# A change to a kernel

A Trainium2 kernel in raw Bass. Each change is traced through the code before it is run; then its result is given, and at the end why.

## The reference

~~~python
import numpy as np
import jax
import jax.numpy as jnp
def _softmax(x, axis=-1):
    return jax.nn.softmax(x, axis=axis)
def _gelu(x):
    return jax.nn.gelu(x, approximate=True)
def _silu(x):
    return jax.nn.silu(x)
def _sigmoid(x):
    return jax.nn.sigmoid(x)
def _layernorm(x, axis=-1, eps=1e-05):
    m = jnp.mean(x, axis=axis, keepdims=True)
    v = jnp.var(x, axis=axis, keepdims=True)
    return (x - m) / jnp.sqrt(v + eps)
def _scatter_add(tgt, idx, src, axis=0):
    return tgt.at[idx].add(src)
def _segment_sum(src, seg, n):
    return jax.ops.segment_sum(src, seg, n)
kernel_name = 'mk_recurrent_d1_jaxref_r8_71ec90'
def setup_inputs(seed: int=0):
    np.random.seed(seed)
    _w = jnp.asarray
    def _L0_attn_setup():
        import jax, jax.numpy as jnp
        import numpy as np
        DIM = 128
        DIM_INNER = 256
        B, S = (4, 512)
        def heinsen_associative_scan_log(log_coeffs, log_values):
            a_star = jnp.cumsum(log_coeffs, axis=1)
            log_h0_plus_b_star = jax.lax.cumlogsumexp(log_values - a_star, axis=1)
            return jnp.exp(a_star + log_h0_plus_b_star)
        key = jax.random.key(seed)
        k1, k2, k3 = jax.random.split(key, 3)
        x = jax.random.normal(k1, (B, S, DIM), dtype=jnp.float32)
        W_hg = jax.random.normal(k2, (DIM, 2 * DIM_INNER), dtype=jnp.float32) / np.sqrt(DIM)
        W_out = jax.random.normal(k3, (DIM_INNER, DIM), dtype=jnp.float32) / np.sqrt(DIM_INNER)
        return {'x': x, 'W_hg': W_hg, 'W_out': W_out}
    _L0_attn_in = _L0_attn_setup()
    def _L0_ffn_setup():
        import jax, jax.numpy as jnp
        import numpy as np
        B, S, D = (2, 256, 128)
        E, K, F = (16, 2, 64)
        FS = 128
        key = jax.random.key(seed)
        ks = jax.random.split(key, 8)
        def w(k, shape, fan_in):
            return jax.random.normal(k, shape, jnp.float32) / np.sqrt(fan_in).astype(np.float32)
        return {'x': jax.random.normal(ks[0], (B, S, D), jnp.float32), 'Wr': w(ks[1], (D, E), D), 'Wg': w(ks[2], (E, D, F), D), 'Wu': w(ks[3], (E, D, F), D), 'Wd': w(ks[4], (E, F, D), F), 'Sg': w(ks[5], (D, FS), D), 'Su': w(ks[6], (D, FS), D), 'Sd': w(ks[7], (FS, D), FS)}
    _L0_ffn_in = _L0_ffn_setup()
    _d = {'L0_attn_x': _L0_attn_in['x'], 'L0_attn_W_hg': _L0_attn_in['W_hg'], 'L0_attn_W_out': _L0_attn_in['W_out'], 'L0_ffn_Wr': _L0_ffn_in['Wr'], 'L0_ffn_Wg': _L0_ffn_in['Wg'], 'L0_ffn_Wu': _L0_ffn_in['Wu'], 'L0_ffn_Wd': _L0_ffn_in['Wd'], 'L0_ffn_Sg': _L0_ffn_in['Sg'], 'L0_ffn_Su': _L0_ffn_in['Su'], 'L0_ffn_Sd': _L0_ffn_in['Sd']}
    _x0 = _d['L0_attn_x']
    _d['L0_attn_x'] = jax.random.normal(jax.random.fold_in(jax.random.key(seed), 1), (32, 256, 128), dtype=_x0.dtype)
    del _x0
    return _d
def reference(L0_attn_x, L0_attn_W_hg, L0_attn_W_out, L0_ffn_Wr, L0_ffn_Wg, L0_ffn_Wu, L0_ffn_Wd, L0_ffn_Sg, L0_ffn_Su, L0_ffn_Sd):
    def _L0_attn_ref(x, W_hg, W_out):
        import jax, jax.numpy as jnp
        import numpy as np
        DIM = 128
        DIM_INNER = 256
        B, S = (4, 512)
        def heinsen_associative_scan_log(log_coeffs, log_values):
            a_star = jnp.cumsum(log_coeffs, axis=1)
            log_h0_plus_b_star = jax.lax.cumlogsumexp(log_values - a_star, axis=1)
            return jnp.exp(a_star + log_h0_plus_b_star)
        hg = jnp.einsum('bsd,de->bse', x, W_hg)
        hidden, gate = jnp.split(hg, 2, axis=-1)
        log_z = jax.nn.log_sigmoid(gate)
        log_coeffs = -jax.nn.softplus(gate)
        hidden_log = jnp.log(jax.nn.relu(hidden) + 0.5)
        log_values = hidden_log + log_z
        h = heinsen_associative_scan_log(log_coeffs, log_values)
        out = jnp.einsum('bse,ed->bsd', h, W_out)
        return out
    def _L0_ffn_ref(x, Wr, Wg, Wu, Wd, Sg, Su, Sd):
        import jax, jax.numpy as jnp
        import numpy as np
        B, S, D = (2, 256, 128)
        E, K, F = (16, 2, 64)
        FS = 128
        b, s, d = x.shape
        T = b * s
        xf = x.reshape(T, d)
        shared = jax.nn.silu(xf @ Sg) * (xf @ Su) @ Sd
        probs = jax.nn.softmax(xf @ Wr, axis=-1)
        topk_p, topk_i = jax.lax.top_k(probs, K)
        n_exp = Wr.shape[1]
        cw = jnp.zeros((T, n_exp), x.dtype).at[jnp.arange(T)[:, None], topk_i].add(topk_p)
        def step(acc, ew):
            wg, wu, wd, c = ew
            y = jax.nn.silu(xf @ wg) * (xf @ wu) @ wd
            return (acc + y * c[:, None], None)
        routed, _ = jax.lax.scan(step, jnp.zeros_like(xf), (Wg, Wu, Wd, cw.T))
        return (routed + shared).reshape(b, s, d)
    x = L0_attn_x
    xn = _layernorm(x, axis=-1)
    s = _L0_attn_ref(xn, L0_attn_W_hg, L0_attn_W_out)
    g = _silu(_L0_ffn_ref(xn, L0_ffn_Wr, L0_ffn_Wg, L0_ffn_Wu, L0_ffn_Wd, L0_ffn_Sg, L0_ffn_Su, L0_ffn_Sd))
    x = x + s * g
    return x
_drawn_inputs = setup_inputs
def setup_inputs(seed=0):
    import zlib
    import numpy as np
    out = dict(_drawn_inputs(seed))
    spreads = {}
    factors = {}
    for name, (base, spread) in spreads.items():
        noise = np.random.default_rng([zlib.crc32(name.encode()), seed]).standard_normal(out[name].shape)
        drawn = base * np.exp(spread * noise) if base else spread * noise
        out[name] = jnp.asarray(drawn.astype(out[name].dtype))
    for name, factor in factors.items():
        out[name] = (out[name] * factor).astype(out[name].dtype)
    return out
~~~

## The kernel

This version passes the check below. Parts that the changes do not touch are left out, as marked.

~~~python
from contextlib import ExitStack
import concourse.bass as bass
from concourse import mybir
F32 = mybir.dt.float32
BF16 = mybir.dt.bfloat16
U32 = mybir.dt.uint32
I32 = mybir.dt.int32
ALU = mybir.AluOpType
ACT = mybir.ActivationFunctionType
AX = mybir.AxisListType
P = 128
CT = 512
TT = CT // P
NH = 2
NUP = 6
BLOCK = 4
FIRST = 10
HEAD = 3
XN = 2
NS = 6
# ... lines 21 to 26 stand in the diff
FREE_CHUNKS = 4
BIG = 3.0e38
def gf4_mul(a, b):
    a1, a0, b1, b0 = a >> 1, a & 1, b >> 1, b & 1
    return ((a1 & b0 ^ a0 & b1 ^ a1 & b1) << 1) | (a0 & b0 ^ a1 & b1)
def line_members(line):
    if line >= 16:
        return [4 * (line - 16) + y for y in range(4)]
    return [4 * x + (gf4_mul(line >> 2, x) ^ (line & 3)) for x in range(4)]
# ... lines 36 to 49 left out
LINES = 20
LINE = 6 * P
X, S_OUT, SHARED = slice(0, P), slice(P, 2 * P), slice(2 * P, 3 * P)
W4 = 3 * P
TOKEN = W4 + BLOCK
RSTD = TOKEN + 2
NBIAS = TOKEN + 3
ROW = W4 + 8
def recurrent_moe_block(nc, x, W_front, W_tail, W_lines, out, S, E, F):
    T, D = x.shape
    NCH = T // CT
    NT = NCH * TT
    assert D == P and E == 16 and BLOCK * F == 2 * P and CT == 2 * S and NCH == 16
    CHUNKS = [range(0, FIRST), range(FIRST, NCH)]
    TILES = [range(c.start * TT, c.stop * TT) for c in CHUNKS]
    SLOTS = (T + LINES * P) // P
    PAIRS0 = FULL_TILES // 2
    USED = SLOTS - 1
    WIDTHS = [2] * ((USED - SINGLES) // 2) + [1] * SINGLES
    PAIRS = len(WIDTHS)
    assert sum(WIDTHS) == USED
    def width(n):
        return WIDTHS[n]
# ... lines 73 to 79 stand in the diff
    slots = nc.dram_tensor("slots", (SLOTS * P, ROW), F32, kind="Internal").ap()
    with ExitStack() as ctx:
        def sb(name, shape, dt=F32):
            return ctx.enter_context(nc.sbuf_tensor(name, shape, dt))
        def sem(name):
            return ctx.enter_context(nc.semaphore(name))
        w_front = sb("w_front", [P, E + 4 * P + 2 * P])
# ... lines 87 to 90 left out
        rev = sb("rev", [P, E])
        iota4 = sb("iota4", [P, BLOCK], U32)
        iota_k = sb("iota_k", [P, LINES], U32)
        tile_row = sb("tile_row", [P, 1])
        line_row = sb("line_row", [P, LINES])
# ... lines 96 to 99 left out
        arena = sb("arena", [P, OWN_LINES * LINE + NT * ROW])
        w_lines = arena[:, 0:LINES * LINE]
        xrow = arena[:, OWN_LINES * LINE:].rearrange("p (t w) -> p t w", w=ROW)
        at = OWN_LINES * LINE + FREE_CHUNKS * TT * ROW
        assert LINES * LINE <= at
        def carve(cols):
            nonlocal at
            at += cols
            assert at <= OWN_LINES * LINE + len(TILES[0]) * ROW
# ... lines 109 to 122 left out
        def after_scans(cols):
            nonlocal late
# ... lines 125 to 133 left out
        TB = max(b - a for a, b in BATCHES)
        TG = max(len(t) for t in TILES)
        lg = sb("lg", [P, NT, E])
        m0 = sb("m0", [P, NT])
# ... lines 138 to 144 stand in the diff
        esum = sb("esum", [P, TG])
        eq4 = sb("eq4", [P, 2, TG, BLOCK])
        oh = [sb(f"oh{g}", [P, LINES, len(t) + 1], BF16) for g, t in enumerate(TILES)]
        cum = [sb(f"cum{g}", [P, LINES, len(t) + 1], BF16) for g, t in enumerate(TILES)]
        carry = [sb(f"carry{g}", [P, LINES, len(t) + 1], BF16) for g, t in enumerate(TILES)]
        cnt = sb("cnt", [P, LINES], U32)
        full = sb("full", [P, LINES], U32)
        rem = sb("rem", [P, LINES], U32)
        onesk = sb("onesk", [P, LINES])
        ends = sb("ends", [P, 3, LINES])
        room = sb("room", [P, LINES])
# ... lines 156 to 164 stand in the diff
        le = sb("le", [P, 3, LINES])
        tk = sb("tk", [P, 3])
        toff = sb("toff", [P, 2], I32)
        psum = lambda name, shape: ctx.enter_context(nc.psum_tensor(name, shape, F32))
        p_u = psum("p_u", [P, 4, CT])
        p_xt, p_s, p_sh, p_lg = psum("p_xt", [P, CT]), psum("p_s", [P, CT]), psum("p_sh", [P, CT]), psum("p_lg", [P, CT])
        s_wfront, s_wtail, s_lines = sem("w_front_landed"), sem("w_tail_landed"), sem("line_weights_landed")
# ... lines 172 to 174 left out
        s_xin = [sem(f"x_landed{k}") for k in range(NCH)]
        s_stat, s_mv, s_ve, s_rstd, s_nb, s_norm = (sem("bn_stats_done"), sem("mean_var_ready"), sem("var_eps_ready"),
                                                    sem("rstd_ready"), sem("bias_ready"), sem("normalised"))
        s_xt, s_xTe, s_lg, s_lgc = sem("xT_in_psum"), sem("xT_ready"), sem("logits_in_psum"), sem("logits_copied")
# ... lines 179 to 184 left out
        s_step = sem("routing_step")
        s_shf, s_exp, s_w4 = sem("shifted_ready"), sem("exp_done"), sem("block_weights_ready")
        s_cum, s_pref, s_pos, s_toff = sem("key_counts_ready"), sem("prefix_in_psum"), sem("positions_ready"), sem("tile_keys_ready")
        s_pread, s_p01, s_spot = sem("prefix_read"), sem("probabilities_ready"), sem("spots_marked")
        s_disp = [sem(f"rows_dispatched{k}") for k in range(WINDOW)]
        s_xg = [sem(f"slot_rows_landed{k}") for k in range(RX)]
        s_xs, s_xst, s_xsTe, s_gu, s_sil, s_hg, s_hw = (sem("slots_normalised"), sem("slot_xT_in_psum"), sem("slot_xT_ready"),
# ... lines 192 to 198 left out
        OFF_HG, OFF_S = E, E + 4 * P
        UPS = [OFF_HG + 2 * P, OFF_HG, OFF_HG + 3 * P, OFF_HG + P, OFF_S, OFF_S + P]
        LATE_PARTS = FREE_CHUNKS
        LATE = (LINES - OWN_LINES) // LATE_PARTS
        assert WINDOW == TT and LATE * LINE * LATE_PARTS <= FREE_CHUNKS * TT * ROW and LATE * LINE <= TT * ROW
        BLANK_BY_DVE = 6
        WARM = 5
        blank = arena[:, 0:SLOTS // 4 * ROW].rearrange("p (n w) -> p n w", w=ROW)
# ... lines 207 to 213 stand in the diff
        def _(sp):
            def load_x(c):
                sp.dma_start(xrow[:, c * TT:(c + 1) * TT, X], x_tiles[c]).then_inc(s_xin[c], 16)
            def load_slots(n):
                if n == 0:
                    for k in range(WINDOW):
                        sp.wait_ge(s_disp[k], 16 * (len(TILES[0]) // WINDOW))
# ... lines 221 to 226 stand in the diff
                rows = slots[first_tile(n) * P:(first_tile(n) + m) * P]
                sp.dma_start(xg[:, n % RX, 0:m], rows.rearrange("(h p) w -> p h w", p=P)).then_inc(s_xg[n % RX], 16)
            sp.dma_start(xrow[:, 0:TT // 2, X], x_tiles[0][:, 0:TT // 2]).then_inc(s_xin[0], 16)
            for c in range(1, NCH):
                load_x(c)
            sp.wait_ge(s_blank, 3)
            for q in range(4):
                rows = slots[q * SLOTS * P // 4:(q + 1) * SLOTS * P // 4]
                sp.dma_start(rows.rearrange("(p n) w -> p (n w)", p=P), arena[:, 0:SLOTS // 4 * ROW]).then_inc(s_init, 16)
            sp.wait_ge(s_init, 64)
            half = OWN_LINES // 2 * LINE
            for k in range(2):
                sp.dma_start(w_lines[:, k * half:(k + 1) * half], W_lines[:, k * half:(k + 1) * half]).then_inc(s_lines, 16)
# ... lines 240 to 247 stand in the diff
                sp.wait_ge(s_out[k], 16 * sum(width(n) for n in range(k, PAIRS, RX)))
        @block.gpsimd
        def _(pool):
# ... lines 251 to 260 left out
            def rstd_first(c):
# ... lines 262 to 264 left out
                nc.gpsimd.tensor_tensor(var_eps[:, :], meanvar[:, c, :, 1], eps[:, :], ALU.add).then_inc(s_ve, 1)
                pool.wait_ge(s_ve, c + 1)
                nc.gpsimd.tensor_tensor(xrow[:, c * TT:(c + 1) * TT, RSTD], var_eps[:, :], minus_half[:, :], ALU.pow)\
                  .then_inc(s_rstd, 1)
            def rstd_of(c):
# ... lines 270 to 273 left out
                nc.gpsimd.tensor_tensor(var_eps[:, :], meanvar[:, k, :, 1], eps[:, :], ALU.add).then_inc(s_ve, 1)
                nc.gpsimd.tensor_tensor(minus_mean[:, :], meanvar[:, k, :, 0], minus_one[:, :], ALU.mult).then_inc(s_ve, 1)
                pool.wait_ge(s_ve, HEAD + 2 * (c - HEAD + 1))
                nc.gpsimd.tensor_tensor(xrow[:, c * TT:(c + 1) * TT, RSTD], var_eps[:, :], minus_half[:, :], ALU.pow)\
                  .then_inc(s_rstd, 1)
                pool.wait_ge(s_rstd, c + 1)
                rows = xrow[:, c * TT:(c + 1) * TT]
                nc.gpsimd.tensor_tensor(rows[:, :, NBIAS], minus_mean[:, :], rows[:, :, RSTD], ALU.mult).then_inc(s_nb, 1)
            nc.gpsimd.memset(ones[:, :], 1.0).then_inc(s_const, 1)
            nc.gpsimd.iota(rev[:, :], [[-1, E]], base=E, channel_multiplier=0,
                           allow_small_or_imprecise_dtypes=True).then_inc(s_const, 1)
            nc.gpsimd.iota(iota4[:, :], [[1, BLOCK]], base=0, channel_multiplier=0).then_inc(s_const, 1)
            nc.gpsimd.iota(iota_k[:, :], [[1, LINES]], base=0, channel_multiplier=0).then_inc(s_const, 1)
            nc.gpsimd.iota(tile_row[:, :], [[0, 1]], base=0, channel_multiplier=P,
                           allow_small_or_imprecise_dtypes=True).then_inc(s_const, 1)
            nc.gpsimd.iota(line_row[:, :], [[P, LINES]], base=0, channel_multiplier=0,
# ... lines 290 to 303 left out
            nc.gpsimd.iota(xrow[:, :, TOKEN:TOKEN + 2].bitcast(U32), [[P, NT], [0, 2]], base=0, channel_multiplier=1)\
# ... lines 305 to 308 left out
            nc.gpsimd.iota(blank[:, :, TOKEN:].bitcast(U32), [[0, SLOTS // 4], [0, ROW - TOKEN]], base=T, channel_multiplier=0)\
              .then_inc(s_blank, 1)
            def dispatch(t):
                if t >= WINDOW:
                    pool.wait_ge(s_disp[t % WINDOW], 16 * (t // WINDOW))
                index = bass.IndirectOffsetOnAxis(pos[:, t:t + 1], 0)
                pool.indirect_dma_start(slots, index, xrow[:, t], None).then_inc(s_disp[t % WINDOW], 16)
            def store_out(n):
                pool.wait_ge(s_o, n + 1)
                for h in range(width(n)):
# ... lines 319 to 335 stand in the diff
                for k, part in enumerate(PARTS[0]):
                    if t == part[0]:
                        pool.wait_ge(s_pos, k + 1)
# ... lines 339 to 345 stand in the diff
                    if t - TILES[1].start == part[0]:
                        pool.wait_ge(s_pos, len(PARTS[0]) + k + 1)
                if t % TT == 0:
# ... lines 349 to 353 left out
        def _(act):
            act.dma_start(xrow[:, TT // 2:TT, X], x_tiles[0][:, TT // 2:]).then_inc(s_xin[0], 16)
# ... lines 356 to 359 left out
            def normalise(c):
# ... lines 361 to 365 left out
                for t in range(TT):
                    row = xrow[:, c * TT + t]
# ... lines 368 to 402 left out
            def exponentials(g):
                t = TILES[g]
                act.wait_ge(s_shf, g + 1)
                nc.scalar.activation(lg[:, t.start:t.stop], lg[:, t.start:t.stop], ACT.Exp)
                nc.scalar.activation(p01[:, 1, t.start:t.stop], p01[:, 1, t.start:t.stop], ACT.Exp).then_inc(s_exp, 1)
            def normalise_slots(n):
# ... lines 409 to 415 left out
                last.then_inc(s_xs, 1)
# ... lines 417 to 441 left out
            for i in range(NCH):
                rec_in(i, 0)
                for c in read(i)[:-1]:
                    copy_xT(c)
# ... lines 446 to 451 stand in the diff
                shared_silu(i)
                if 1 <= i < NCH - 1:
# ... lines 454 to 463 stand in the diff
            copy_down(NCH - 1)
            copy_slot_xT(1)
            for n in range(PAIRS):
# ... lines 467 to 480 left out
        def _(dve):
            steps = 0
            def ln_stats(c):
                k = c % NS
                dve.wait_ge(s_xin[c], 16 if c else 32)
                for t in range(TT):
                    last = nc.vector.bn_stats(stats[:, k, t], xrow[:, c * TT + t, X])
# ... lines 488 to 494 left out
            def normalise_first(c):
                rows = xrow[:, c * TT:(c + 1) * TT]
                dve.wait_ge(s_rstd, c + 1)
                nc.vector.scalar_tensor_tensor(out=rows[:, :, NBIAS], in0=meanvar[:, c, :, 0], scalar=-1.0,
                                               in1=rows[:, :, RSTD], op0=ALU.mult, op1=ALU.mult).then_inc(s_nb, 1)
# ... lines 500 to 507 left out
            def copy_logits(chunks):
                a, b = chunks[0], chunks[-1] + 1
                dve.wait_ge(s_lg, b)
                nc.vector.tensor_copy(lg[:, a * TT:b * TT].rearrange("p t e -> p (t e)"), p_lg[:, 0:(b - a) * TT * E])\
                  .then_inc(s_lgc, b - a)
            def rec_scan(c, j):
# ... lines 514 to 516 left out
                nc.vector.scalar_tensor_tensor(out=rec_v[:, j], in0=rec_v[:, j], scalar=0.5, in1=rec_z[:, j],
                                               op0=ALU.add, op1=ALU.mult).then_inc(s_v, 1)
# ... lines 519 to 533 left out
            def first_of(q, source, best, which):
# ... lines 535 to 542 left out
                nc.vector.tensor_tensor(eq[:, 0:n], eq[:, 0:n], revs, ALU.mult).then_inc(s_step, 1)
# ... lines 544 to 547 left out
            def route_top(q):
                nonlocal steps
                a, b = BATCHES[q]
                n = b - a
                revs = rev[:, :].rearrange("p (t e) -> p t e", t=1).to_broadcast([P, n, E])
                dve.wait_ge(s_lgc, b // TT)
                first_of(q, lg[:, a:b], m0, 0)
                nc.vector.tensor_tensor(eq[:, 0:n], revs, per_expert(r01[:, 0, a:b], n), ALU.is_equal).then_inc(s_step, 1)
                dve.wait_ge(s_step, steps + 1)
                nc.vector.scalar_tensor_tensor(out=lg2[:, 0:n], in0=eq[:, 0:n], scalar=-BIG, in1=lg[:, a:b],
                                               op0=ALU.mult, op1=ALU.add).then_inc(s_step, 1)
                steps += 2
                dve.wait_ge(s_step, steps)
            def route_second(q):
                a, b = BATCHES[q]
                first_of(q, lg2[:, 0:b - a], m1, 1)
            def route_keys(g):
# ... lines 565 to 570 left out
                nc.vector.tensor_scalar(i01[:, :, a:b], r01[:, :, a:b], -1.0, float(E), ALU.mult, ALU.add).then_inc(s_step, 1)
# ... lines 572 to 576 left out
                nc.vector.tensor_scalar(both, d, 4.0, 2.0, ALU.is_lt, ALU.mult).then_inc(s_step, 1)
# ... lines 578 to 582 left out
                nc.vector.tensor_tensor(place[:, :, a:b], i01[:, :, a:b],
                                        d.rearrange("p (k t) -> p k t", k=1).to_broadcast([P, 2, n]),
# ... lines 585 to 602 left out
            def shift_logits(g):
                t = TILES[g]
                a, b, n = t.start, t.stop, len(t)
                nc.vector.tensor_tensor(p01[:, 1, a:b], m1[:, a:b], m0[:, a:b], ALU.subtract)
                nc.vector.tensor_tensor(lg[:, a:b], lg[:, a:b], per_expert(m0[:, a:b], n), ALU.subtract).then_inc(s_shf, 1)
            def probabilities(g):
                nonlocal steps
                t = TILES[g]
                a, b, n = t.start, t.stop, len(t)
                if g:
                    dve.wait_ge(s_w4, g)
                fours = iota4[:, :].rearrange("p (k t w) -> p k t w", k=1, t=1).to_broadcast([P, 2, n, BLOCK])
                spots = place[:, :, a:b].rearrange("p k (t w) -> p k t w", w=1).to_broadcast([P, 2, n, BLOCK])
                nc.vector.tensor_tensor(eq4[:, :, 0:n], fours, spots, ALU.is_equal).then_inc(s_step, 1)
                dve.wait_ge(s_exp, g + 1)
                nc.vector.tensor_reduce(esum[:, 0:n], lg[:, a:b], AX.X, ALU.add).then_inc(s_step, 1)
                dve.wait_ge(s_step, steps + 2)
                nc.vector.reciprocal(p01[:, 0, a:b], esum[:, 0:n]).then_inc(s_step, 1)
# ... lines 621 to 626 stand in the diff
                a, b, n = t.start, t.stop, len(t)
                lines = iota_k[:, :].rearrange("p (l t) -> p l t", t=1).to_broadcast([P, LINES, n])
                keys = key[:, a:b].rearrange("p (l t) -> p l t", l=1).to_broadcast([P, LINES, n])
                nc.vector.tensor_tensor(oh[g][:, :, 1:n + 1], lines, keys, ALU.is_equal).then_inc(s_step, 1)
                steps += 1
                dve.wait_ge(s_step, steps)
                nc.vector.tensor_tensor_scan(cum[g][:, :, :].rearrange("p l t -> p (l t)"),
                                             carry[g][:, :, :].rearrange("p l t -> p (l t)"),
                                             oh[g][:, :, :].rearrange("p l t -> p (l t)"), 0.0, ALU.mult, ALU.add)\
                  .then_inc(s_cum, 1)
            def key_bases(g):
                nonlocal steps
                width = PARTS[g][0][1] - PARTS[g][0][0]
                counts = p_lg[:, LINES * width:LINES * (width + 1)]
                dve.wait_ge(s_pref, 1 if g == 0 else len(PARTS[0]) + 1)
                if g == 0:
                    nc.vector.tensor_scalar(cnt[:, :], counts, 0.0, None, ALU.add).then_inc(s_step, 1)
                    dve.wait_ge(s_step, steps + 1)
                    nc.vector.tensor_scalar(full[:, :], cnt[:, :], 7, 7, ALU.logical_shift_right, ALU.logical_shift_left)\
                      .then_inc(s_step, 1)
                    nc.vector.tensor_scalar(rem[:, :], cnt[:, :], P - 1, None, ALU.bitwise_and).then_inc(s_step, 1)
                    dve.wait_ge(s_step, steps + 3)
                    nc.vector.tensor_tensor_scan(ends[:, 0], onesk[:, :], full[:, :], 0.0, ALU.mult, ALU.add).then_inc(s_step, 1)
                    dve.wait_ge(s_step, steps + 4)
                    nc.vector.tensor_tensor(base[:, :], ends[:, 0], full[:, :], ALU.subtract).then_inc(s_step, 1)
                    nc.vector.tensor_scalar(fresh[:, :], line_row[:, :], ends[:, 0, LINES - 1:LINES], None, ALU.add)\
                      .then_inc(s_step, 1)
                    nc.vector.tensor_scalar(room[:, :], full[:, :], 0.0, None, ALU.add).then_inc(s_step, 1)
                    dve.wait_ge(s_step, steps + 7)
                    nc.vector.tensor_tensor(delta[:, :], fresh[:, :], ends[:, 0], ALU.subtract).then_inc(s_step, 1)
                    nc.vector.tensor_scalar(ends[:, 1], fresh[:, :], float(P), None, ALU.add).then_inc(s_step, 1)
                    steps += 9
                else:
                    nc.vector.scalar_tensor_tensor(out=cnt[:, :], in0=counts, scalar=float(P - 1), in1=rem[:, :],
                                                   op0=ALU.add, op1=ALU.add).then_inc(s_step, 1)
                    nc.vector.tensor_scalar(room[:, :], rem[:, :], -1.0, float(P), ALU.mult, ALU.add).then_inc(s_step, 1)
                    nc.vector.tensor_tensor(base[:, :], fresh[:, :], rem[:, :], ALU.add).then_inc(s_step, 1)
                    dve.wait_ge(s_step, steps + 3)
                    nc.vector.tensor_scalar(full[:, :], cnt[:, :], 7, 7, ALU.logical_shift_right, ALU.logical_shift_left)\
                      .then_inc(s_step, 1)
                    dve.wait_ge(s_step, steps + 4)
                    nc.vector.tensor_scalar(full[:, :], full[:, :], float(P), float(P), ALU.max, ALU.subtract).then_inc(s_step, 1)
                    dve.wait_ge(s_step, steps + 5)
                    nc.vector.tensor_tensor_scan(ends[:, 2], onesk[:, :], full[:, :], ends[:, 1, LINES - 1:LINES],
                                                 ALU.mult, ALU.add).then_inc(s_step, 1)
                    dve.wait_ge(s_step, steps + 6)
                    nc.vector.tensor_tensor(delta[:, :], ends[:, 2], full[:, :], ALU.subtract).then_inc(s_step, 1)
                    dve.wait_ge(s_step, steps + 7)
                    nc.vector.scalar_tensor_tensor(out=delta[:, :], in0=delta[:, :], scalar=float(-P), in1=fresh[:, :],
                                                   op0=ALU.add, op1=ALU.subtract).then_inc(s_step, 1)
                    steps += 8
                dve.wait_ge(s_step, steps)
            def tile_keys(g):
                nonlocal steps
                n = 3 if g else 1
                nc.vector.tensor_scalar(le[:, 0:n], ends[:, 0:n], tile_row[:, :], None, ALU.is_le).then_inc(s_step, 1)
                dve.wait_ge(s_step, steps + 1)
                nc.vector.tensor_reduce(tk[:, 0:1], le[:, 0:n].rearrange("p k l -> p (k l)"), AX.X, ALU.add).then_inc(s_step, 1)
                steps += 2
                dve.wait_ge(s_step, steps)
                if g:
                    for k in range(1, 3):
                        nc.vector.tensor_scalar(tk[:, k:k + 1], tk[:, 0:1], float(k * LINES), float(-LINES),
                                                ALU.is_ge, ALU.mult).then_inc(s_step, 1)
                    dve.wait_ge(s_step, steps + 2)
                    for k in range(1, 3):
                        nc.vector.tensor_tensor(tk[:, 0:1], tk[:, 0:1], tk[:, k:k + 1], ALU.add).then_inc(s_step, 1)
                        dve.wait_ge(s_step, steps + 2 + k)
                    steps += 4
                nc.vector.tensor_scalar(toff[:, g:g + 1], tk[:, 0:1], float(LINES - 1), float(LINE), ALU.min, ALU.mult)\
                  .then_inc(s_toff, 1)
            def positions(g, k):
                nonlocal steps
                a, b = PARTS[g][k]
                n, t0 = b - a, TILES[g].start
                dve.wait_ge(s_pref, (len(PARTS[0]) if g else 0) + k + 1)
                def per_tile(v):
                    return v[:, :].rearrange("p (l t) -> p l t", t=1).to_broadcast([P, LINES, n])
                prefix = p_lg[:, 0:LINES * n].rearrange("p (l t) -> p l t", l=LINES)
                rank, extra = ptmp[:, :, 0:n], moved[:, :, 0:n]
                nc.vector.tensor_tensor(extra, prefix, per_tile(room), ALU.subtract).then_inc(s_step, 1)
                nc.vector.tensor_tensor(rank, prefix, per_tile(base), ALU.add).then_inc(s_pread, 1)
                dve.wait_ge(s_step, steps + 1)
                nc.vector.scalar_tensor_tensor(out=extra, in0=extra, scalar=0.0, in1=per_tile(delta), op0=ALU.is_ge,
                                               op1=ALU.mult).then_inc(s_step, 1)
                dve.wait_ge(s_step, steps + 2)
                dve.wait_ge(s_pread, (len(PARTS[0]) if g else 0) + k + 1)
                nc.vector.tensor_tensor(rank, rank, extra, ALU.add).then_inc(s_step, 1)
                dve.wait_ge(s_step, steps + 3)
                nc.vector.tensor_tensor(rank, rank, oh[g][:, :, 1 + a:1 + b], ALU.mult).then_inc(s_step, 1)
                steps += 4
                dve.wait_ge(s_step, steps)
                nc.vector.tensor_reduce(pos[:, t0 + a:t0 + b], rank.rearrange("p l t -> p t l"), AX.X, ALU.max)\
                  .then_inc(s_pos, 1)
            def block_gated(n):
# ... lines 722 to 726 left out
                nc.vector.tensor_tensor(hg[:, 0:m], p_u[:, b:b + m, 2 * P:4 * P], sil[:, n % 2, 0:m], ALU.mult).then_inc(s_hg, 1)
            def block_weighted(n):
# ... lines 729 to 732 left out
                for h in range(width(n)):
                    weight = xg[:, n % RX, h, W4:W4 + BLOCK].rearrange("p (b f) -> p b f", f=1).to_broadcast([P, BLOCK, F])
                    last = nc.vector.tensor_tensor(hw[:, n % 2, h].rearrange("p (b f) -> p b f", b=BLOCK),
                                                   hg[:, h].rearrange("p (b f) -> p b f", b=BLOCK), weight, ALU.mult)
                last.then_inc(s_hw, 1)
            def add_shared(n):
# ... lines 739 to 741 left out
                nc.vector.tensor_tensor(shared, p_s[:, 0:m * P].rearrange("p (h d) -> p h d", h=m), shared, ALU.add)\
                  .then_inc(s_ffn, 1)
            def out_rows(n):
                dve.wait_ge(s_gate, n + 1)
                dve.wait_ge(s_xs, n + 1)
                rows = xg[:, n % RX, 0:width(n)]
                nc.vector.tensor_tensor(rows[:, :, SHARED], rows[:, :, SHARED], rows[:, :, S_OUT], ALU.mult).then_inc(s_sg, 1)
                dve.wait_ge(s_sg, n + 1)
                nc.vector.tensor_tensor(rows[:, :, X], rows[:, :, X], rows[:, :, SHARED], ALU.add).then_inc(s_o, 1)
# ... lines 751 to 756 left out
            normalise_first(1)
            ln_stats(HEAD)
            normalise_first(2)
# ... lines 760 to 780 stand in the diff
                if i == 13:
                    key_bases(1)
                for c in STATS.get(i, []):
# ... lines 784 to 789 left out
                rec_scan(i, 1)
                if i == 0:
                    ln_stats(HEAD + 2)
# ... lines 793 to 812 stand in the diff
                    add_shared(n - 2)
                block_weighted(n)
                if n >= 2:
# ... lines 816 to 821 left out
        def _(pe):
# ... lines 823 to 829 left out
            def logits(chunks):
                first = chunks[0]
                pe.wait_ge(s_xTe, chunks[-1] + 1)
# ... lines 833 to 839 stand in the diff
                        last = nc.tensor.matmul(p_lg[:, at:at + E], xT[:, c % XB, t * P:(t + 1) * P], w_front[:, 0:E],
                                                start=True, stop=True)
                last.then_inc(s_lg, len(chunks))
            def up(c, q):
# ... lines 844 to 859 left out
            def rec_down(c):
                pe.wait_ge(s_scan, NH * (c + 1))
                if c == 0:
                    pe.wait_ge(s_wtail, 16)
                if c >= 1:
                    pe.wait_ge(s_se, c)
                for t in range(TT):
                    for j in range(NH):
                        last = nc.tensor.matmul(p_s[:, t * P:(t + 1) * P], rec_h[:, c % 2, j, t * P:(t + 1) * P],
                                                w_tail[:, j * P:(j + 1) * P], start=j == 0, stop=j == NH - 1)
                last.then_inc(s_ds, 1)
            def shared_down(c):
                pe.wait_ge(s_gated, c + 1)
                if c >= 1:
                    pe.wait_ge(s_she, c)
                for t in range(TT):
                    last = nc.tensor.matmul(p_sh[:, t * P:(t + 1) * P], prod[:, c % 2, t * P:(t + 1) * P],
                                            w_tail[:, NH * P:], start=True, stop=True)
                last.then_inc(s_dsh, 1)
            def prefix(g, k):
                a, b = PARTS[g][k]
                n, total = b - a, len(TILES[g])
# ... lines 882 to 888 stand in the diff
                nc.tensor.matmul(target, tri[:, :], oh[g][:, :, 1 + a:1 + b], start=True, stop=False)
                last = nc.tensor.matmul(target, ones[:, :], cum[g][:, :, a:b], start=False, stop=True)
                if k == 0:
                    last = nc.tensor.matmul(p_lg[:, LINES * n:LINES * (n + 1)], ones[:, :],
                                            cum[g][:, :, total:total + 1], start=True, stop=True)
                last.then_inc(s_pref, 1)
            def slot_transpose(n):
                pe.wait_ge(s_xs, n + 1)
                if n == 0:
                    pe.wait_ge(s_xTe, NCH)
                else:
                    pe.wait_ge(s_xsTe, n)
                for h in range(width(n)):
                    last = nc.tensor.transpose(p_xt[:, h * P:(h + 1) * P], xs[:, n % 2, h], ident[:, :])
                last.then_inc(s_xst, 1)
            line_at = {}
            def load_keys(n):
                g = 0 if n < PAIRS0 else 1
                if n in (0, PAIRS0):
                    pe.wait_ge(s_toff, g + 1)
                for h in range(width(n)):
                    tile = first_tile(n) + h
                    line_at[tile] = nc.tensor.value_load(toff[tile:tile + 1, g:g + 1], min_val=0, max_val=(LINES - 1) * LINE)
# ... lines 912 to 918 stand in the diff
                    pe.wait_ge(s_gated, NCH)
                else:
                    pe.wait_ge(s_hg, n - 1)
                for h in range(width(n)):
                    last = nc.tensor.matmul(p_u[:, n % 2 * 2 + h], xsT[:, n % 2, h * P:(h + 1) * P],
                                            w_lines[:, bass.DynSlice(line_at[first_tile(n) + h], 4 * P)], start=True, stop=True)
                last.then_inc(s_gu, 1)
            def hidden_transpose(n):
                pe.wait_ge(s_hw, n + 1)
                if n == 0:
                    pe.wait_ge(s_she, NCH)
# ... lines 930 to 936 left out
            def slot_down(n):
                pe.wait_ge(s_hTe, n + 1)
                if n == 0:
                    pe.wait_ge(s_se, NCH)
                else:
                    pe.wait_ge(s_ffn, n)
                for h in range(width(n)):
                    at = line_at.pop(first_tile(n) + h)
                    for b in range(2):
                        last = nc.tensor.matmul(p_s[:, h * P:(h + 1) * P], hT[:, n % 2, 2 * h + b],
                                                w_lines[:, bass.DynSlice(at + (4 + b) * P, P)], start=b == 0, stop=b == 1)
# ... lines 948 to 953 left out
            for i in range(NCH):
                up(i, 0)
                if i == 13:
                    prefix(1, 0)
                up(i, 1)
                if i == 0:
                    logits([0])
# ... lines 961 to 964 left out
                if i >= 1:
                    rec_down(i - 1)
                    shared_down(i - 1)
                for c in read(i)[-1:]:
                    transpose_x(c)
                if i == 6:
                    prefix(0, 0)
                if i == 14:
                    prefix(1, 1)
                up(i, 4)
# ... lines 975 to 988 stand in the diff
            for n in range(1, PAIRS):
                if n + 1 < PAIRS:
                    slot_transpose(n + 1)
# ... lines 992 to 1001 left out
def kernel(**inputs):
# ... lines 1003 to 1009 left out
    E, _, F = given["L0_ffn_Wg"].shape
# ... lines 1011 to 1014 left out
    members = [line_members(k) for k in range(LINES)]
    laid_out = [
# ... lines 1017 to 1020 left out
        ("W_lines", _np.concatenate([part for m in members for part in (
# ... lines 1022 to 1033 left out
~~~

## The check

Each version is built for the chip and then run in the instruction-level simulator with its race detector on. The run must end, and the outputs must be finite and agree with the reference within bounds. A version can fail by a data race, a semaphore race, a deadlock, NaN or inf, wrong values, a read of memory that it has not written, or a refusal by the build. The simulator fills memory that was never written with NaN and refuses most reads of bytes that still belong to an earlier tile.

## Change 1, to the kernel above

~~~diff
--- before.py
+++ after.py
@@ -21,6 +21,7 @@
 XB = 8
 RX = 10
 SINGLES = 7
+AHEAD = 4
 WINDOW = 4
 FULL_TILES = 20
 OWN_LINES = 12
@@ -73,7 +74,7 @@
     def first_tile(n):
         return sum(WIDTHS[:n])
     assert SLOTS % 4 == 0 and FULL_TILES * P <= len(TILES[0]) * P - LINES * (P - 1)
-    BATCHES = [(0, 12), (12, 20), (20, 28), (28, 36), (36, 40), (40, 52), (52, 64)]
+    BATCHES = [(0, 20), (20, 36), (36, 40), (40, 64)]
     PARTS = [[(0, 8), (8, 24), (24, 40)], [(0, 12), (12, 24)]]
     x_tiles = x.rearrange("(c t p) d -> c p t d", p=P, t=TT)
     out_tiles = out.rearrange("(c t p) d -> c p t d", p=P, t=TT)
@@ -138,7 +139,6 @@
         m1 = sb("m1", [P, NT])
         r01 = sb("r01", [P, 2, NT])
         i01 = sb("i01", [P, 2, NT], U32)
-        k_a, k_b, k_c, k_d, k_e = (sb(f"k_{n}", [P, TG], U32) for n in "abcde")
         key = sb("key", [P, NT], U32)
         place = sb("place", [P, 2, NT], U32)
         p01 = sb("p01", [P, 2, NT])
@@ -156,9 +156,10 @@
         base = sb("base", [P, LINES])
         delta = sb("delta", [P, LINES])
         fresh = sb("fresh", [P, LINES])
-        TP = max(b - a for part in PARTS for a, b in part)
+        TP = max(max(b - a for part in PARTS for a, b in part), -(-TB * E // LINES))
         moved = sb("moved", [P, LINES, TP])
         ptmp = sb("ptmp", [P, LINES, TP])
+        k_a, k_b, k_c, k_d, k_e = (ptmp.rearrange("p l t -> p (l t)")[:, n * TG:(n + 1) * TG].bitcast(U32) for n in range(5))
         eq = moved.rearrange("p l t -> p (l t)")[:, 0:TB * E].rearrange("p (t e) -> p t e", e=E)
         lg2 = ptmp.rearrange("p l t -> p (l t)")[:, 0:TB * E].rearrange("p (t e) -> p t e", e=E)
         pos = sb("pos", [P, NT], U32)
@@ -207,7 +208,7 @@
         READ = {i: [2 * i + 1, 2 * i + 2] for i in range(6)} | {i: [i + 7] for i in range(6, NCH - 7)}
         EARLY_LOGITS = READ[5][-1] + 1
         LATE_LOGITS = list(range(EARLY_LOGITS, NCH))
-        STATS = {1: [6, 7], 2: [8, 9], 3: [10, 11, 12], 4: [13, 14], 5: [15]}
+        STATS = {1: [6, 7, 8, 9], 2: [10], 3: [11, 12, 13, 14], 4: [15]}
         def read(i):
             return READ.get(i, [])
         @block.sync
@@ -221,6 +222,8 @@
                 if n == PAIRS0:
                     for k in range(WINDOW):
                         sp.wait_ge(s_disp[k], 16 * (NT // WINDOW))
+                if AHEAD <= n < PAIRS0:
+                    sp.wait_ge(s_xs, n - AHEAD + 1)
                 if n >= RX:
                     sp.wait_ge(s_out[n % RX], 16 * sum(width(k) for k in range(n % RX, n, RX)))
                 m = width(n)
@@ -240,8 +243,12 @@
             for k in range(LATE_PARTS):
                 for j in range(WINDOW):
                     sp.wait_ge(s_disp[j], 16 * (k + 1))
-                part = slice((OWN_LINES + k * LATE) * LINE, (OWN_LINES + (k + 1) * LATE) * LINE)
-                sp.dma_start(w_lines[:, part], W_lines[:, part]).then_inc(s_lines, 16)
+                for line in range(OWN_LINES + k * LATE, OWN_LINES + (k + 1) * LATE):
+                    if line % LATE:
+                        for j in range(WINDOW // 2):
+                            sp.wait_ge(s_disp[j], 16 * (k + 2))
+                    part = slice(line * LINE, (line + 1) * LINE)
+                    sp.dma_start(w_lines[:, part], W_lines[:, part]).then_inc(s_lines, 16)
             for n in range(PAIRS):
                 load_slots(n)
             for k in range(RX):
@@ -319,17 +326,16 @@
                     index = bass.IndirectOffsetOnAxis(xg[:, n % RX, h, TOKEN:TOKEN + 1].bitcast(U32), 0)
                     pool.indirect_dma_start(out, index, xg[:, n % RX, h, X], None, bounds_check=T - 1, oob_is_err=False)\
                         .then_inc(s_out[n % RX], 16)
-            def block_weights(g):
-                t = TILES[g]
-                a, b, n = t.start, t.stop, len(t)
-                pool.wait_ge(s_p01, g + 1)
-                weights = p01[:, :, a:b].rearrange("p k (t w) -> p k t w", w=1).to_broadcast([P, 2, n, BLOCK])
-                nc.gpsimd.tensor_tensor(eq4[:, :, 0:n], eq4[:, :, 0:n], weights, ALU.mult).then_inc(s_spot, 1)
-                pool.wait_ge(s_spot, g + 1)
-                nc.gpsimd.tensor_tensor(xrow[:, a:b, W4:W4 + BLOCK], eq4[:, 0, 0:n], eq4[:, 1, 0:n], ALU.add).then_inc(s_w4, 1)
+            def first_weights():
+                b = len(TILES[0])
+                pool.wait_ge(s_p01, 1)
+                weights = p01[:, :, 0:b].rearrange("p k (t w) -> p k t w", w=1).to_broadcast([P, 2, b, BLOCK])
+                nc.gpsimd.tensor_tensor(eq4[:, :, 0:b], eq4[:, :, 0:b], weights, ALU.mult).then_inc(s_spot, 1)
+                pool.wait_ge(s_spot, 1)
+                nc.gpsimd.tensor_tensor(xrow[:, 0:b, W4:W4 + BLOCK], eq4[:, 0, 0:b], eq4[:, 1, 0:b], ALU.add).then_inc(s_w4, 1)
             for c in range(HEAD + 2, NCH):
                 rstd_of(c)
-            block_weights(0)
+            first_weights()
             pool.wait_ge(s_w4, 1)
             pool.wait_ge(s_init, 64)
             for t in TILES[0]:
@@ -339,7 +345,6 @@
                 if t % TT == 0:
                     pool.wait_ge(s_she, t // TT + 1)
                 dispatch(t)
-            block_weights(1)
             pool.wait_ge(s_w4, 2)
             for t in TILES[1]:
                 for k, part in enumerate(PARTS[1]):
@@ -446,6 +451,10 @@
                 rec_in(i, 1)
                 for c in read(i)[-1:]:
                     copy_xT(c)
+                if i == 6:
+                    exponentials(0)
+                if i == 12:
+                    exponentials(1)
                 if i == NCH - 1:
                     copy_down(i - 1)
                     normalise_slots(0)
@@ -454,10 +463,6 @@
                     copy_down(i - 1)
                 for c in read(i + 1):
                     normalise(c)
-                if i == 5:
-                    exponentials(0)
-                if i == 11:
-                    exponentials(1)
             copy_slot_xT(0)
             for n in range(1, 3):
                 normalise_slots(n)
@@ -621,6 +626,15 @@
                 steps += 3
                 dve.wait_ge(s_step, steps)
                 nc.vector.tensor_tensor(p01[:, 1, a:b], p01[:, 1, a:b], p01[:, 0, a:b], ALU.mult).then_inc(s_p01, 1)
+            def late_weights():
+                nonlocal steps
+                a, b, n = TILES[1].start, TILES[1].stop, len(TILES[1])
+                weights = p01[:, :, a:b].rearrange("p k (t w) -> p k t w", w=1).to_broadcast([P, 2, n, BLOCK])
+                dve.wait_ge(s_p01, 2)
+                nc.vector.tensor_tensor(eq4[:, :, 0:n], eq4[:, :, 0:n], weights, ALU.mult).then_inc(s_step, 1)
+                steps += 1
+                dve.wait_ge(s_step, steps)
+                nc.vector.tensor_tensor(xrow[:, a:b, W4:W4 + BLOCK], eq4[:, 0, 0:n], eq4[:, 1, 0:n], ALU.add).then_inc(s_w4, 1)
             def count_keys(g):
                 nonlocal steps
                 t = TILES[g]
@@ -760,21 +774,19 @@
             copy_logits([0])
             dve.wait_ge(s_const, CONSTS)
             for i in range(NCH):
-                if 1 <= i <= 5:
-                    route_top(i - 1)
-                    route_second(i - 1)
+                if i in (2, 4, 5):
+                    route_top(i // 2 - 1 + i % 2)
+                    route_second(i // 2 - 1 + i % 2)
                 if i == 5:
                     shift_logits(0)
                 if i == 6:
                     count_keys(0)
                 if i == 9:
-                    route_top(5)
-                    route_second(5)
+                    route_top(3)
                 if i == 10:
-                    route_top(6)
-                    route_second(6)
+                    route_second(3)
+                    shift_logits(1)
                 if i == 11:
-                    shift_logits(1)
                     route_keys(1)
                 if i == 12:
                     count_keys(1)
@@ -793,20 +805,21 @@
                 if i <= 5:
                     copy_logits(read(i))
                 if i == 6:
+                    key_bases(0)
                     probabilities(0)
                 shared_gated(i)
-                if i == 6:
-                    key_bases(0)
-                if 6 <= i <= 8:
-                    positions(0, i - 6)
-                if i == 9:
+                if i in (6, 7, 9):
+                    positions(0, (i - 5) // 2 if i > 7 else i - 6)
+                if i == 8:
                     copy_logits(LATE_LOGITS)
                 if i == 12:
+                    tile_keys(0)
                     probabilities(1)
                 if 13 <= i <= 14:
                     positions(1, i - 13)
-            for g in range(2):
-                tile_keys(g)
+                if i == 13:
+                    late_weights()
+            tile_keys(1)
             for n in range(PAIRS):
                 block_gated(n)
                 if n >= 2:
@@ -833,7 +846,7 @@
                 if first >= 1:
                     pe.wait_ge(s_lgc, first)
                 if first == EARLY_LOGITS:
-                    pe.wait_ge(s_pos, len(PARTS[0]))
+                    pe.wait_ge(s_pos, 2)
                 for c in chunks:
                     for t in range(TT):
                         at = ((c - first) * TT + t) * E
@@ -882,7 +895,7 @@
                 pe.wait_ge(s_cum, g + 1)
                 if g == 0 and k == 0:
                     pe.wait_ge(s_const, CONSTS)
-                pe.wait_ge(s_lgc, NCH if g else EARLY_LOGITS)
+                pe.wait_ge(s_lgc, NCH if g or k == 2 else EARLY_LOGITS)
                 if g or k:
                     pe.wait_ge(s_pos, len(PARTS[0]) * g + k)
                 target = p_lg[:, 0:LINES * n]
@@ -912,7 +925,7 @@
             def gate_up(n):
                 pe.wait_ge(s_xsTe, n + 1)
                 if n == 0:
-                    pe.wait_ge(s_lines, 16 * (2 + LATE_PARTS))
+                    pe.wait_ge(s_lines, 16 * (2 + LATE_PARTS * LATE))
                     pe.wait_ge(s_relu, NH * NCH)
                 elif n == 1:
                     pe.wait_ge(s_silu, NCH)
@@ -975,14 +988,16 @@
                 up(i, 5)
                 if i <= 5:
                     logits(read(i))
-                if i in (7, 8):
-                    prefix(0, i - 6)
+                if i == 7:
+                    prefix(0, 1)
+                if i == 8:
+                    logits(LATE_LOGITS)
                 if i == 9:
-                    logits(LATE_LOGITS)
+                    prefix(0, 2)
+            rec_down(NCH - 1)
+            slot_transpose(0)
+            shared_down(NCH - 1)
             load_keys(0)
-            slot_transpose(0)
-            rec_down(NCH - 1)
-            shared_down(NCH - 1)
             slot_transpose(1)
             gate_up(0)
             load_keys(1)
~~~

### Trace

1. The diff, in order.
 - `AHEAD = 4`: throttle for `load_slots`.
 - `BATCHES` becomes four batches, the last (40, 64).
 - `k_a..k_e` lose their own tensors; they become slices of `ptmp`. `TP` also covers `TB * E`.
 - `STATS`: timing of `ln_stats`.
 - SP: extra wait on `s_xs`; late lines load one by one, on `s_disp` and `s_lines`.
 - Pool: `block_weights` becomes `first_weights`; the second group moves to DVE as `late_weights` (`eq4`, `xrow`, `s_w4`).
 - ACT: `exponentials` at trips 6 and 12.
 - DVE: routing, `key_bases(0)`, `positions(0, ·)`, the late `copy_logits` and `tile_keys` move.
 - PE: `logits(LATE_LOGITS)` at trip 8 with `s_pos` 2, `prefix(0, 2)` at trip 9 with `s_lgc` 16, `s_lines` total, tail order.

2. Sizes. TB = 24 and TG = 40. TP = max(16, ceil(384/20)) = 20, so `moved` and `ptmp` hold 400 words per partition. `eq` and `lg2` take 384 and the five `k_` slices take 200. All fit. Dropping five 40-word tensors offsets the growth of 80 words in each of the two scratch tensors.

3. Do the route batches find their logits? Copies run chunk 0, then 1-2 at trip 0, 3-4 at trip 1, up to 11-12 at trip 5. Trip 2 runs batch 0 and needs `s_lgc` 5, reached at trip 1. Trip 4 gives 4//2-1+0 = 1, needing 9, reached at trip 3. Trip 5 gives 2, needing 10, reached at trip 4 (11). Trip 9 runs batch 3, needing 16, reached by the copy at trip 8. These counts hold.

4. PE and `p_lg`. `EARLY_LOGITS` is 13, so the late chunks are 13, 14, 15 and fill columns 0..191. They wait for `s_pos` 2, signalled by `positions(0, 1)` at DVE trip 7, so the prefix of part 1 has been read. `prefix(0, 2)` then waits `s_lgc` 16 and `s_pos` 2, and DVE supplies 16 at the end of its trip 8. Could it deadlock? PE issues the late logits at its trip 8 and DVE waits for them at its trip 8 after `shared_gated(8)`, so nothing there waits on a later PE trip in the printed lines. The counts column block 160..179 of part 0 is read by `key_bases(0)` at trip 6, before `positions(0, 0)` lets part 1 overwrite it.

5. Scratch lifetimes in `ptmp`. Its users are now `lg2`, `k_a..k_e` and `rank`. `lg2` is written by `nc.vector.scalar_tensor_tensor(out=lg2[:, 0:n], ...)` in `route_top` and read by `first_of(q, lg2[:, 0:b - a], m1, 1)` in `route_second`. At trips 2, 4 and 5 the two calls are adjacent, so nothing intervenes. For batch 3 they are split: `route_top(3)` at trip 9, `route_second(3)` at trip 10. What runs on DVE between them?

6. At the end of trip 9 stands `if i in (6, 7, 9): positions(0, (i - 5) // 2 if i > 7 else i - 6)`. For i = 9 this is part 2, (24, 40), n = 16. It sets `rank, extra = ptmp[:, :, 0:n], moved[:, :, 0:n]` and executes `nc.vector.tensor_tensor(rank, prefix, per_tile(base), ALU.add)`. That writes words 20l + t for l = 0..19 and t = 0..15: 320 words, of which the ones below 384 lie in `lg2`. Only columns 16..19 of each line row keep the masked logits. Nothing in the printed lines rewrites `lg2` before trip 10. The damage to `moved` is harmless, because `first_of` fills `eq` anew.

7. Is it a race? Every writer and reader is on DVE. `route_top` ends with `dve.wait_ge(s_step, steps)` and `positions` waits on `s_step` before its final reduce, which reads `rank`; the later read of `lg2` therefore finds the completed rank values. The accesses are ordered and the bytes have been written. The fault is in the data only.

8. What values? After `ALU.mult` with `oh[0]`, each of the 16 columns holds one nonzero word, the slot row of that token, and zeros elsewhere. Slot rows span 0 to several thousand, since `base` is the running sum of full line counts over 5120 tokens. Viewed as 24 tiles by 16 experts, roughly 16 words in each partition are such numbers. `m1` for those tiles of group 1 becomes that number, usually in the hundreds or thousands.

9. Follow `m1`. `shift_logits(1)` at trip 10 computes `p01[:, 1, a:b]` = m1 - m0, with m0 a real logit of a few units. ACT at trip 12 runs `ACT.Exp` on it. exp of anything above about 88.7 overflows fp32, so inf is stored. `esum` comes from `lg`, which is intact, so `p01[:, 0]` stays finite and positive, and their product stays inf. In `late_weights`, `eq4 * weights` multiplies inf by 0 at the unselected spots and gives NaN, which the add places in `xrow[..., W4:W4 + BLOCK]`. Those weights scale the slot hidden units, so the outputs of group 1 tokens would be NaN.

10. Does something else stop the run before trip 12? `ln_stats` order: lines of `STATS` cover 6..15 once each. `first_weights` waits `s_p01` 1, reached at trip 6, and `probabilities(1)` waits `s_w4` 1 before reusing `eq4`. `late_weights` waits `s_p01` 2 and signals `s_w4` 2, which Pool awaits before group 1. `exponentials(0)` on ACT at trip 6 needs `shift_logits(0)` from trip 5. `key_bases(0)` is before every `positions`.

11. Late lines. Line 12 + 2k starts at column 1536k of the freed region and both lines end at 1536k + 1536, under 1568(k+1), so chunk k having dispatched frees them. The added waits on `s_disp[0]` and `s_disp[1]` reach at most 16*5 = 80 of the first group's 160. `s_lines` totals 16*(2+8) = 160, matching the PE wait. These loads are only collected by the full total, which suits the Trainium skill's DMA page: intermediate semaphore values do not say which bytes landed.

12. `AHEAD`: `load_slots(4)` waits `s_xs` 1, from `normalise_slots(0)`, which needs only slot load 0. n = 9 waits 6. No cycle shows. `tile_keys(0)` at trip 12 runs before `key_bases(1)` at trip 13 and reads only `ends[:, 0]`.

13. The k slices: `route_keys(1)` at trip 11 follows `route_second(3)`, and `positions(1, 0)` comes at trip 13. The call of `route_keys(0)` is not printed; the verdict does not need it.

14. Weighing: `positions(0, 2)` overwrites `lg2` between the two halves of batch 3 on every schedule, as all are in one queue. The values are finite but huge, and the exponential turns them into inf, then NaN, before any comparison with the reference. Plain wrong values is the nearest alternative; a race is not suggested, since the overwrite is ordered. Forecast: inf or NaN.

Verdict before the run: it produces NaN or inf (chance of passing: 3 in 100).

### Result

The version produced NaN or inf.

~~~text
NonfiniteError: dt.float32@p01_set+104:[[128, 128], [1, 24]]_acted has 1449 nonfinite elements, 47.16796875%
~~~

## Trying a fix

Step 6 found it: `rank` replaces `lg2` between `route_top(3)` and `route_second(3)`. In `p01_set+104`, 104 is 64 + 40, so `[1, 24]` is `p01[:, 1, 40:64]`, already nonfinite after `ACT.Exp`: 1449 of 3072. Both routing calls must precede `positions(0, 2)`.

~~~diff
--- before.py
+++ after.py
@@ -784,6 +784,6 @@
                 if i == 9:
                     route_top(3)
+                    route_second(3)
                 if i == 10:
-                    route_second(3)
                     shift_logits(1)
                 if i == 11:
~~~

The masked logits are now consumed in trip 9 before `positions(0, 2)` writes `ptmp`, as in the other batches, so `m1` holds real logits. The shared `steps` count follows issue order and needs no change. `prefix(0, 2)` waits only for counts supplied by trip 8, so no cycle arises. What remains is a later fault that the stop at the exponential hid, in `late_weights`, the late lines or the PE tail; their printed counts agree. Chance of passing: 82 in 100.

The patched version passed the check.

The patched version passes, so the printed counts that follow trip 9 hold together in the simulator; it was not run on a chip. The patch cures the fault and gives up only the spreading of batch 3 over two trips. "Both routing calls must precede `positions(0, 2)`" is too strong: both at trip 10, after it, would also keep `lg2` whole, with `shift_logits(1)` still behind them.

## Why change 1 failed

The rule comes from the code: `lg2` and `rank` are views of one buffer, `ptmp`, so no `positions` may run between the `route_top` and the `route_second` of a batch. Before the change every batch called the two back to back, the late ones as `route_top(5)` and `route_top(6)`, each with its second half. All the accesses are ordered on DVE, so a chip would compute the same bad values (not run).

The trace in hindsight. Step 6 decided it, by finding `positions(0, 2)` between the two halves of batch 3; steps 8 and 9 carried the overwritten values to the overflow at trip 12. One detail of step 6 is false: "Only columns 16..19 of each line row keep the masked logits". That holds for rows 0 to 18; in row 19 those columns are words 396 to 399, outside `lg2`, so 76 words survive. The result settles that nothing stopped the run before the exponential. The NaN that step 9 predicts in `late_weights` was never reached in a run. The reading of `lg2` inside `first_of` rested partly on left-out lines, and the placing of `route_keys(0)` was left open; the patched version passes with it where it stands.

To carry over. When a change splits a producer and its consumer across loop trips, list every view of the shared scratch buffer and check which of them is written between the two calls, even when all the work is on one engine: where the waits order the accesses, no race is reported and the data are still lost.
